# Vector engine schedule for finishing an attention tile: splitting the step and placing its parts among the score maxima

A Trainium2 kernel in raw Bass, reviewed for correctness before it was run.

## The reference

~~~python
import numpy as np
import jax
import jax.numpy as jnp
def _softmax(x, axis=-1):
    return jax.nn.softmax(x, axis=axis)
def _gelu(x):
    return jax.nn.gelu(x, approximate=True)
def _silu(x):
    return jax.nn.silu(x)
def _sigmoid(x):
    return jax.nn.sigmoid(x)
def _layernorm(x, axis=-1, eps=1e-05):
    m = jnp.mean(x, axis=axis, keepdims=True)
    v = jnp.var(x, axis=axis, keepdims=True)
    return (x - m) / jnp.sqrt(v + eps)
def _scatter_add(tgt, idx, src, axis=0):
    return tgt.at[idx].add(src)
def _segment_sum(src, seg, n):
    return jax.ops.segment_sum(src, seg, n)
kernel_name = 'mk_perceiver_d1_seqx_r8_b615aa'
def setup_inputs(seed: int=0):
    np.random.seed(seed)
    _w = jnp.asarray
    def _rec_inputs():
        import jax
        import jax.numpy as jnp
        _rk = jax.random.key(seed)
        x = -0.0002928 + 1 * jax.random.normal(jax.random.fold_in(_rk, 1), (32, 32, 128), jnp.float32)
        _lenS = 32 - jax.random.randint(jax.random.fold_in(_rk, 7), (32,), 0, max(1, 32 // 4) + 1, jnp.int32)
        _lenS2 = 257 - jax.random.randint(jax.random.fold_in(_rk, 8), (32,), 0, max(1, 257 // 4) + 1, jnp.int32)
        _ctx_1024P = jax.random.normal(jax.random.fold_in(_rk, 11), (32, 16, 128), jnp.float32)
        _ctx_1024c = jax.random.dirichlet(jax.random.fold_in(_rk, 511), 0.3 * jnp.ones((16,), jnp.float32), (32, 257))
        _ctx_1024t = jnp.einsum('bsk,bkd->bsd', _ctx_1024c, _ctx_1024P)
        _ctx_1024t = _ctx_1024t * jax.lax.rsqrt(jnp.mean(jnp.square(_ctx_1024t)) + 1e-12) * 0.953939
        ctx_1024 = 4.13588e-05 + 0.999923 * (_ctx_1024t + 0.3 * jax.random.normal(jax.random.fold_in(_rk, 611), (32, 257, 128), jnp.float32))
        return (x, ctx_1024)
    x, ctx_1024 = _rec_inputs()
    def _L0_xattn_setup():
        import jax, jax.numpy as jnp
        import numpy as np
        FEATURE_DIM = 128
        NUM_HEADS = 16
        HEAD_DIM = FEATURE_DIM // NUM_HEADS
        key = jax.random.key(seed)
        ks = jax.random.split(key, 11)
        B, SQ, SKV, D = (4, 128, 256, FEATURE_DIM)
        s = 1.0 / np.sqrt(D)
        return {'query': jax.random.normal(ks[0], (B, SQ, D), jnp.float32), 'key': jax.random.normal(ks[1], (B, SKV, D), jnp.float32), 'value': jax.random.normal(ks[2], (B, SKV, D), jnp.float32), 'wq': jax.random.normal(ks[3], (D, D), jnp.float32) * s, 'bq': jnp.zeros((D,), jnp.float32), 'wk': jax.random.normal(ks[4], (D, D), jnp.float32) * s, 'bk': jnp.zeros((D,), jnp.float32), 'wv': jax.random.normal(ks[5], (D, D), jnp.float32) * s, 'bv': jnp.zeros((D,), jnp.float32), 'wo': jax.random.normal(ks[6], (D, D), jnp.float32) * s, 'bo': jnp.zeros((D,), jnp.float32)}
    _L0_xattn_all = _L0_xattn_setup()
    _L0_xattn_in = {k: v for k, v in _L0_xattn_all.items() if k in ('wq', 'bq', 'wk', 'bk', 'wv', 'bv', 'wo', 'bo')}
    del _L0_xattn_all
    def _L0_attn_setup():
        import jax, jax.numpy as jnp
        import numpy as np
        B_, T_, D_ = (8, 512, 128)
        def _reference_tuple_inner(u, WA, WB, WAf, WBf, w1, w2, b, Wc):
            bsz, seq_len, _ = u.shape
            xf = jnp.concatenate([u[:, :1], jnp.einsum('btd,ed->bte', u[:, 1:], WB)], axis=1)
            xb = jnp.concatenate([jnp.einsum('btd,ed->bte', u[:, 1:], WBf), u[:, -1:]], axis=1)
            gamma = jax.nn.sigmoid(xf @ w1.T + xb @ w2.T + b)
            y = gamma * (xf + xb) + (1.0 - gamma) * u
            final_output = jax.nn.sigmoid(y @ Wc.T).reshape(bsz, seq_len)
            return (y, gamma, final_output)
        key = jax.random.key(seed)
        ks = jax.random.split(key, 9)
        s = 1.0 / np.sqrt(D_)
        return {'u': jax.random.normal(ks[0], (B_, T_, D_), dtype=jnp.float32), 'WA': jax.random.uniform(ks[1], (D_, D_), jnp.float32, -s, s), 'WB': jax.random.uniform(ks[2], (D_, D_), jnp.float32, -s, s), 'WAf': jax.random.uniform(ks[3], (D_, D_), jnp.float32, -s, s), 'WBf': jax.random.uniform(ks[4], (D_, D_), jnp.float32, -s, s), 'w1': jax.random.uniform(ks[5], (1, D_), jnp.float32, -s, s), 'w2': jax.random.uniform(ks[6], (1, D_), jnp.float32, -s, s), 'b': jnp.zeros((1,), dtype=jnp.float32), 'Wc': jax.random.uniform(ks[7], (1, D_), jnp.float32, -s, s)}
    _L0_attn_all = _L0_attn_setup()
    _L0_attn_in = {k: v for k, v in _L0_attn_all.items() if k in ('WA', 'WB', 'WAf', 'WBf', 'w1', 'w2', 'b', 'Wc')}
    del _L0_attn_all
    def _L0_ffn_setup():
        import jax, jax.numpy as jnp
        import numpy as np
        E = 8
        TOPK = 2
        D = 128
        F = 512
        B, S = (2, 64)
        def _gmm(x, W, expert_onehot):
            return jnp.einsum('te,td,edf->tf', expert_onehot, x, W)
        key = jax.random.key(seed)
        k1, k2, k3, k4, k5 = jax.random.split(key, 5)
        scale_d = 1.0 / np.sqrt(D)
        scale_f = 1.0 / np.sqrt(F)
        return {'inputs': jax.random.normal(k1, (B, S, D), jnp.float32), 'gate_kernel': jax.random.normal(k2, (D, E), jnp.float32) * scale_d, 'w0': jax.random.normal(k3, (E, D, F), jnp.float32) * scale_d, 'w1': jax.random.normal(k4, (E, D, F), jnp.float32) * scale_d, 'wo': jax.random.normal(k5, (E, F, D), jnp.float32) * scale_f}
    _L0_ffn_all = _L0_ffn_setup()
    _L0_ffn_in = {k: v for k, v in _L0_ffn_all.items() if k in ('gate_kernel', 'w0', 'w1', 'wo')}
    del _L0_ffn_all
    return {'x': x, 'ctx_1024': ctx_1024, 'L0_xattn_wq': _L0_xattn_in['wq'], 'L0_xattn_bq': _L0_xattn_in['bq'], 'L0_xattn_wk': _L0_xattn_in['wk'], 'L0_xattn_bk': _L0_xattn_in['bk'], 'L0_xattn_wv': _L0_xattn_in['wv'], 'L0_xattn_bv': _L0_xattn_in['bv'], 'L0_xattn_wo': _L0_xattn_in['wo'], 'L0_xattn_bo': _L0_xattn_in['bo'], 'L0_attn_WA': _L0_attn_in['WA'], 'L0_attn_WB': _L0_attn_in['WB'], 'L0_attn_WAf': _L0_attn_in['WAf'], 'L0_attn_WBf': _L0_attn_in['WBf'], 'L0_attn_w1': _L0_attn_in['w1'], 'L0_attn_w2': _L0_attn_in['w2'], 'L0_attn_b': _L0_attn_in['b'], 'L0_attn_Wc': _L0_attn_in['Wc'], 'L0_ffn_gate_kernel': _L0_ffn_in['gate_kernel'], 'L0_ffn_w0': _L0_ffn_in['w0'], 'L0_ffn_w1': _L0_ffn_in['w1'], 'L0_ffn_wo': _L0_ffn_in['wo']}
def reference(x, ctx_1024, L0_xattn_wq, L0_xattn_bq, L0_xattn_wk, L0_xattn_bk, L0_xattn_wv, L0_xattn_bv, L0_xattn_wo, L0_xattn_bo, L0_attn_WA, L0_attn_WB, L0_attn_WAf, L0_attn_WBf, L0_attn_w1, L0_attn_w2, L0_attn_b, L0_attn_Wc, L0_ffn_gate_kernel, L0_ffn_w0, L0_ffn_w1, L0_ffn_wo):
    import jax
    import jax.numpy as jnp
    def _L0_xattn_ref(query, key, value, wq, bq, wk, bk, wv, bv, wo, bo):
        import jax, jax.numpy as jnp
        import numpy as np
        FEATURE_DIM = 128
        NUM_HEADS = 16
        HEAD_DIM = FEATURE_DIM // NUM_HEADS
        B, SQ, D = query.shape
        H, HD = (NUM_HEADS, HEAD_DIM)
        q = (query @ wq.T + bq).reshape(B, SQ, H, HD).transpose(0, 2, 1, 3)
        k = (key @ wk.T + bk).reshape(B, -1, H, HD).transpose(0, 2, 1, 3)
        v = (value @ wv.T + bv).reshape(B, -1, H, HD).transpose(0, 2, 1, 3)
        scores = jnp.einsum('bhqd,bhkd->bhqk', q, k) / jnp.sqrt(jnp.asarray(HD, q.dtype))
        attn = jax.nn.softmax(scores, axis=-1)
        ctx = jnp.einsum('bhqk,bhkd->bhqd', attn, v)
        ctx = ctx.transpose(0, 2, 1, 3).reshape(B, SQ, D)
        return ctx @ wo.T + bo
    def _L0_attn_ref(u, WA, WB, WAf, WBf, w1, w2, b, Wc):
        import jax, jax.numpy as jnp
        import numpy as np
        B_, T_, D_ = (8, 512, 128)
        def _reference_tuple_inner(u, WA, WB, WAf, WBf, w1, w2, b, Wc):
            bsz, seq_len, _ = u.shape
            xf = jnp.concatenate([u[:, :1], jnp.einsum('btd,ed->bte', u[:, 1:], WB)], axis=1)
            xb = jnp.concatenate([jnp.einsum('btd,ed->bte', u[:, 1:], WBf), u[:, -1:]], axis=1)
            gamma = jax.nn.sigmoid(xf @ w1.T + xb @ w2.T + b)
            y = gamma * (xf + xb) + (1.0 - gamma) * u
            final_output = jax.nn.sigmoid(y @ Wc.T).reshape(bsz, seq_len)
            return (y, gamma, final_output)
        return _reference_tuple_inner(u, WA, WB, WAf, WBf, w1, w2, b, Wc)[0]
    def _L0_ffn_ref(inputs, gate_kernel, w0, w1, wo):
        import jax, jax.numpy as jnp
        import numpy as np
        E = 8
        TOPK = 2
        D = 128
        F = 512
        B, S = (2, 64)
        def _gmm(x, W, expert_onehot):
            return jnp.einsum('te,td,edf->tf', expert_onehot, x, W)
        dtype = inputs.dtype
        gate_logits = jnp.einsum('bsd,de->bse', inputs, gate_kernel)
        weights, selected_experts = jax.lax.top_k(gate_logits, TOPK)
        weights = jax.nn.softmax(weights.astype(jnp.float32), axis=-1).astype(dtype)
        inputs_2d = jnp.reshape(inputs, (-1, D))
        flat_sel = jnp.ravel(selected_experts)
        sort_idx = jnp.argsort(flat_sel)
        rep = jnp.repeat(inputs_2d, TOPK, axis=0)
        sorted_hidden = jnp.take(rep, sort_idx, axis=0)
        T = flat_sel.shape[0]
        group_sizes = jnp.zeros((E,), jnp.int32).at[flat_sel].add(1)
        expert_ids = jnp.repeat(jnp.arange(E), group_sizes, total_repeat_length=T)
        onehot = jax.nn.one_hot(expert_ids, E, dtype=dtype)
        layer_1 = _gmm(sorted_hidden, w0, onehot)
        layer_2 = _gmm(sorted_hidden, w1, onehot)
        intermediate = jax.nn.silu(layer_1) * layer_2
        layer_3 = _gmm(intermediate, wo, onehot)
        unsort = jnp.take(layer_3, jnp.argsort(sort_idx), axis=0)
        combined = unsort * jnp.ravel(weights)[:, None]
        out = jnp.sum(combined.reshape(-1, TOPK, D), axis=1)
        return out.reshape(inputs.shape).astype(dtype)
    x = x + _L0_xattn_ref(_layernorm(x, axis=-1), ctx_1024, ctx_1024, L0_xattn_wq, L0_xattn_bq, L0_xattn_wk, L0_xattn_bk, L0_xattn_wv, L0_xattn_bv, L0_xattn_wo, L0_xattn_bo)
    x = x + _L0_attn_ref(_layernorm(x, axis=-1), L0_attn_WA, L0_attn_WB, L0_attn_WAf, L0_attn_WBf, L0_attn_w1, L0_attn_w2, L0_attn_b, L0_attn_Wc)
    x = x + _L0_ffn_ref(_layernorm(x, axis=-1), L0_ffn_gate_kernel, L0_ffn_w0, L0_ffn_w1, L0_ffn_wo)
    return x
_drawn_inputs = setup_inputs
def setup_inputs(seed=0):
    import zlib
    import numpy as np
    out = dict(_drawn_inputs(seed))
    spreads = {'L0_xattn_bq': (0.0, 0.1),
     'L0_xattn_bk': (0.0, 0.1),
     'L0_xattn_bv': (0.0, 0.1),
     'L0_xattn_bo': (0.0, 0.1)}
    factors = {}
    for name, (base, spread) in spreads.items():
        noise = np.random.default_rng([zlib.crc32(name.encode()), seed]).standard_normal(out[name].shape)
        drawn = base * np.exp(spread * noise) if base else spread * noise
        out[name] = jnp.asarray(drawn.astype(out[name].dtype))
    for name, factor in factors.items():
        out[name] = (out[name] * factor).astype(out[name].dtype)
    return out
~~~

## The kernel before

This version passed the check below.

Parts that the change does not touch are left out, as marked.

~~~python
from contextlib import ExitStack
import concourse.bass as bass
from concourse import mybir
F32 = mybir.dt.float32
F32R = mybir.dt.float32r
BF16 = mybir.dt.bfloat16
I32 = mybir.dt.int32
U32 = mybir.dt.uint32
ALU = mybir.AluOpType
ACT = mybir.ActivationFunctionType
AX = mybir.AxisListType
B, SQ, D = 32, 32, 128
SKV = 257
KEYS = 256
H, HD = 16, 8
G, J = 4, 4
TOK = B * SQ
NT = TOK // 128
BPT = 128 // SQ
E, F, FC = 8, 512, 4
HALF = TOK // 2
HT = NT // 2
TOPK = 2
SLOT_TILES = (TOPK * TOK + E * 127) // 128
SLOT_BUFS = 6
Y_BUFS = 4
TABLE_ROWS = TOPK * TOK
ROW = D + 2
EPS = 1e-5
Q_SCALE = float(HD) ** -0.5
W_Q, W_K, W_V, W_O, W_B, W_BF = (slice(n * D, (n + 1) * D) for n in range(6))
V_BQ, V_BK, V_BV, V_W1, V_W2, V_B = (slice(n, n + 1) for n in range(6))
KV_BUFS, CTX_BUFS = 4, 3
HEAD_GROUPS = ((0, 1), (1, 4), (4, 8))
LATE_TILES = HEAD_GROUPS[2]
def build(nc, x, ctx_keys, ctx_last, weights, vectors, rows, gate, w01, wo, out):
    with ExitStack() as stack:
        def sb(name, shape, dt=F32):
            return stack.enter_context(nc.sbuf_tensor(name, shape, dt))
        def sem(name):
            return stack.enter_context(nc.semaphore(name))
# ... lines 42 to 131 left out
        planes = nc.dram_tensor("planes", (TOPK * TOK, D), F32).ap()
        table = nc.dram_tensor("table", (TABLE_ROWS + 1, ROW), F32).ap()
        bank = [stack.enter_context(nc.psum_tensor(f"bank{n}", [128, 512], F32)) for n in range(8)]
# ... lines 135 to 196 left out
        def late_step(b):
            i = LATE_TILES[0] + (b - 1) // 2
            if b < 1 or i >= LATE_TILES[1]:
                return None, None
            return ("turn", "queries")[(b - 1) % 2], i
        def slot_loads(s):
# ... lines 203 to 243 left out
        def _(pool):
# ... lines 245 to 258 left out
            def head_inverse_roots(n):
                pool.wait_ge(head_var, n + 1)
                t = slice(*HEAD_GROUPS[n])
                if n == 2:
                    pool.tensor_tensor(rstd[:, t], var_eps[:, t], minus_half[:, t], ALU.pow).then_inc(head_rstd, 1)
                else:
                    own(pool.tensor_tensor(rstd[:, t], var_eps[:, t], minus_half[:, t], ALU.pow))
                    pool.tensor_tensor(shift[:, t], minus_mean[:, t], rstd[:, t], ALU.mult).then_inc(head_shift, 1)
# ... lines 267 to 278 left out
            pool.wait_ge(vec_in, 16)
            pool.tensor_scalar(kv_bias[:, 0, :], kv_bias[:, 0, :], vec_sb[:, V_BK], None, ALU.add).then_inc(kv_bias_ready, 1)
            def expert_constants():
                own(pool.memset(head_rows[:], 1.0))
# ... lines 283 to 309 left out
            def side_constants():
# ... lines 311 to 314 left out
                pool.memset(turn_gate[2][:, D:D + 1], 0.0)
                pool.tensor_scalar(turn_gate[2][:, 0:D], ident[:], -1.0, None, ALU.mult).then_inc(turn_gate_ready, 1)
                pool.wait_ge(row_in, 16)
                for n in range(2):
# ... lines 319 to 325 left out
            def queries(i):
                if i >= 2:
                    pool.wait_ge(scores_done, G * BPT * (i - 1))
                if i < LATE_TILES[0]:
                    pool.wait_ge(head_q_ready, 1)
                else:
                    pool.wait_ge(late_q_ready, i - LATE_TILES[0] + 1)
                shape = [128, BPT, J, SQ]
# ... lines 334 to 360 left out
            for b in range(B + 2):
                if b + 2 < B:
                    last_key(b + 2)
                if 1 <= b <= B:
                    keep_last(b - 1)
                if b % BPT == 1 and b + BPT < B:
                    queries(b // BPT + 1)
                if b >= 2:
                    add_heads(b - 2)
                if b % BPT == 1 and b > BPT:
                    spread_scales(b // BPT - 1)
                if b == 4:
# ... lines 373 to 388 left out
            def gather(s):
                pool.indirect_dma_start(slot_sb[s % SLOT_BUFS][:], None, table,
                                        bass.IndirectOffsetOnAxis(slot_row[:, s:s + 1], 0)
                                        ).then_inc(slot_in[s % SLOT_BUFS], 16)
# ... lines 393 to 403 left out
            for s in range(SLOT_TILES):
                pool.wait_ge(y_ready, s + 1)
                pool.indirect_dma_start(
                    planes, bass.IndirectOffsetOnAxis(y_row[s % Y_BUFS][:], 0), y_sb[s % Y_BUFS][:], None,
                    bounds_check=last_row, oob_is_err=False).then_inc(y_stored[s % Y_BUFS], 16)
                if s + SLOT_BUFS < SLOT_TILES:
# ... lines 410 to 511 left out
        def _(pe):
# ... lines 513 to 533 left out
            def keys_values(b):
# ... lines 535 to 537 left out
                if b == 0:
                    pe.wait_ge(ctx_first_in, 16)
                else:
                    pe.wait_ge(ctx_in[i % CTX_BUFS], 16 * (i // CTX_BUFS + 1))
                ctx = ctx_sb[i % CTX_BUFS]
# ... lines 543 to 547 left out
            def scores(b):
                pe.wait_ge(kv_ready, b + 1)
                pe.wait_ge(k_last_ready, b + 1)
                if b < BPT:
                    pe.wait_ge(first_q_ready, b + 1)
                else:
                    pe.wait_ge(qbd_ready, b // BPT)
                for g in range(G):
# ... lines 556 to 574 left out
            def weigh_values(b):
                pe.wait_ge(pt0_ready, b + 1)
                pe.wait_ge(pt1_ready, b + 1)
                if b == 0:
                    pe.wait_ge(head_q_ready, 1)
                else:
                    pe.wait_ge(o_masked_ready, b)
                if b > BPT and b % BPT == 1:
                    pe.wait_ge(spread_read, b // BPT)
                step, i = late_step(b)
# ... lines 585 to 595 left out
                last.then_inc(pv_done, 1)
                if b >= BPT and b % BPT == 0:
                    spread(b // BPT - 1)
            pe.wait_ge(consts_ready, 1)
            keep_warm(10)
            head_turn(0, pt_bank[0])
            pe.wait_ge(w_in, 16)
            pe.wait_ge(last_in, 16)
            pe.matmul(s_bank[0][:, 0:B], w_sb[:, W_K], last_sb[:], start=True, stop=True)
            pe.matmul(s_bank[0][:, B:2 * B], w_sb[:, W_V], last_sb[:], start=True, stop=True).then_inc(kl_done, 1)
            keys_values(0)
            head_queries(0, pt_bank[1][:, 0:128])
            keep_warm(2)
            pe.wait_ge(kl_ready, 1)
            scores(0)
            keys_values(1)
            head_turn(1, o_bank)
            for b in range(B):
                if b + 1 < B:
                    scores(b + 1)
                if b + 2 < B:
                    keys_values(b + 2)
                turn_probs(b)
                if b >= 1:
                    weigh_values(b - 1)
                else:
                    head_queries(1, o_bank[:, 0:384])
            weigh_values(B - 1)
            def output_product(n):
                pe.wait_ge(att_ready, HT * (n + 1))
                for t in range(HT):
                    last = pe.matmul(bank[2 + n][:, tile(t)], att_ft[:, tile(HT * n + t)], w_sb[:, W_O],
                                     start=True, stop=True)
                last.then_inc(wo_done, 1)
            output_product(0)
            pe.wait_ge(o_masked_ready, B)
            spread(NT - 1)
            output_product(1)
            keep_clock_up(3, bank[6])
            for n in range(2):
                turn(1, n, norm_tok, bank[4 + n])
            for n in range(2):
                pe.wait_ge(norm_ft_ready[n], 1)
                for m in range(2):
                    pe.matmul(bank[2 * m + n][:], w_sb[:, (W_B, W_BF)[m]], norm_ft[:, half(n)],
                              start=True, stop=True).then_inc(mix_done, 1)
            pe.wait_ge(turn_gate_ready, 1)
            for n in range(2):
                pe.wait_ge(xf_ready, n + 1)
                pe.wait_ge(xb_ready, n + 1)
                pe.wait_ge(edges_ready, n + 1)
                for t in range(HT):
                    b = slice(BPT * (HT * n + t), BPT * (HT * n + t + 1))
                    tokens = (xf_ft[:, b, :].rearrange("p b q -> p (b q)"), xb_ft[:, b, :].rearrange("p b q -> p (b q)"),
                              norm_ft[:, tile(HT * n + t)])
                    for m in range(3):
                        last = pe.matmul(mixed(n, t), tokens[m], turn_gate[m][:], start=(m == 0), stop=(m == 2))
                last.then_inc(mix_turned, 1)
            pe.wait_ge(gate_in, 16)
            keep_clock_up(5, bank[3])
            for n in range(2):
                turn(2, n, rows_tok[:, :, 0, 0:D], bank[n])
            for n in range(2):
                pe.wait_ge(norm_ft_ready[n], 2)
                for t in range(HT):
                    last = pe.matmul(bank[2 + n][:, E * t:E * (t + 1)], norm_ft[:, tile(HT * n + t)], gate_sb[:],
                                     start=True, stop=True)
                last.then_inc(logits_done, 1)
            pe.wait_ge(chosen_ready, 1)
            pe.wait_ge(consts_ready, 10)
            for t in range(NT):
                last = pe.matmul(bank[7][:, 128:128 + E], ones[:], chosen[:, t, :], start=(t == 0),
                                 stop=(t == NT - 1))
            last.then_inc(ranks_done, 1)
            pe.matmul(bank[6][:, 0:NT * E], before[:], chosen[:].rearrange("p t e -> p (t e)"),
                      start=True, stop=False, skip_group_check=True)
            for t in range(1, NT):
                last = pe.matmul(bank[6][:, t * E:NT * E], ones[:],
                                 chosen[:, 0:NT - t, :].rearrange("p t e -> p (t e)"),
                                 start=False, stop=(t == NT - 1), skip_group_check=True)
            last.then_inc(ranks_done, 1)
            pe.wait_ge(row_in_tile_ready, 2)
            for n in range(TOPK * NT):
                if n % NT == 0:
                    pe.wait_ge(at_slot_ready, n // NT + 1)
                for part in range(2):
                    last = pe.matmul(bank[5][:, 0:SLOT_TILES], at_slot[:, n, :], row_in_tile[:, part, n, :],
                                     start=(n == 0 and part == 0), stop=(n == TOPK * NT - 1 and part == 1))
            last.then_inc(slot_row_done, 1)
            def turn_slots(s):
                pe.wait_ge(slot_in[s % SLOT_BUFS], slot_loads(s))
                if s >= 1:
                    pe.wait_ge(slot_ft_ready, s)
                pe.transpose(bank[7][:, 0:128], slot_sb[s % SLOT_BUFS][:, 0:D], ident[:]).then_inc(slot_turned, 1)
            def half_hidden(s, m):
                if m == 0:
                    pe.wait_ge(slot_ft_ready, s + 1)
                pe.wait_ge((gate_w_ready, up_w_ready)[m], s + 1)
                if s >= 2:
                    pe.wait_ge((silu_ready, hid_ready)[m], s - 1)
                for c in range(FC):
                    last = pe.matmul(bank[2 * m + s % 2][:, tile(c)], w01_now[s % 2][:, m, tile(c)], slot_ft[s % 2][:],
                                     start=True, stop=True)
                last.then_inc((gate_half_done, up_half_done)[m], 1)
            def project(s):
                pe.wait_ge(hid_ready, s + 1)
                if s >= 1:
                    pe.wait_ge(y_ready, s)
                for c in range(FC):
                    last = pe.matmul(bank[5][:, 0:D], hid_ft[s % 2][:, c, :],
                                     wo_sb[:, bass.ds(expert[s], 1), c, :].rearrange("p e d -> p (e d)"),
                                     start=(c == 0), stop=(c == FC - 1))
                last.then_inc(y_done, 1)
            pe.wait_ge(tile_expert_ready, 1)
            pe.wait_ge(expert_in, 32 * E)
            expert = {}
            def load_expert(s):
                expert[s] = pe.value_load(tile_expert[0:1, s:s + 1], min_val=0, max_val=E - 1)
            load_expert(0)
            turn_slots(0)
            for s in range(SLOT_TILES):
                half_hidden(s, 0)
                if s + 1 < SLOT_TILES:
                    load_expert(s + 1)
                if s + 1 < SLOT_TILES:
                    turn_slots(s + 1)
                half_hidden(s, 1)
                if s >= 1:
                    project(s - 1)
            project(SLOT_TILES - 1)
        @block.vector
        def _(dve):
            steps = [0]
            def own(ins):
                steps[0] += 1
                ins.then_inc(dve_step, 1)
                dve.wait_ge(dve_step, steps[0])
            def statistics(n, src):
                for t in range(HT * n, HT * (n + 1)):
                    last = dve.bn_stats(stats[:, t, :], src[:, t, :])
                own(last)
                for t in range(HT * n, HT * (n + 1)):
                    last = dve.bn_aggr(mean_var[:, t, :], stats[:, t, :])
                own(last)
                if n == 0:
                    dve.tensor_scalar(minus_mean[:], mean_var[:, 0:HT, 0], -1.0, None, ALU.mult)
                dve.tensor_scalar(var_eps[:, half_tiles(n)], mean_var[:, half_tiles(n), 1], EPS, None, ALU.add
                                  ).then_inc(var_ready, 1)
            def normalise(nth, src, dst):
                dve.wait_ge(rstd_ready, nth)
                for t in range(HT, NT):
                    last = dve.tensor_scalar(dst[:, t, :], src[:, t, :], mean_var[:, t, 0:1],
                                             rstd[:, t:t + 1], ALU.subtract, ALU.mult)
                last.then_inc(normed[1], 1)
            def features(nth, src_bank):
                dve.wait_ge(norm_turned, 2 * nth)
                dve.tensor_copy(norm_ft[:, half(1)], src_bank[:]).then_inc(norm_ft_ready[1], 1)
            def head_statistics(n):
                dve.wait_ge(x_in[min(n, 1)], 16)
                group = range(*HEAD_GROUPS[n])
                for t in group:
                    last = dve.bn_stats(stats[:, t, :], x_tok[:, t, :])
                own(last)
                for t in group:
                    last = dve.bn_aggr(mean_var[:, t, :], stats[:, t, :])
                own(last)
                t = slice(*HEAD_GROUPS[n])
                if n < 2:
                    dve.tensor_scalar(minus_mean[:, t], mean_var[:, t, 0], -1.0, None, ALU.mult)
                dve.tensor_scalar(var_eps[:, t], mean_var[:, t, 1], EPS, None, ALU.add).then_inc(head_var, 1)
            def head_normalise(n):
                dve.wait_ge(head_rstd, 1)
                for t in range(*HEAD_GROUPS[n]):
                    last = dve.tensor_scalar(norm_tok[:, t, :], x_tok[:, t, :], mean_var[:, t, 0:1],
                                             rstd[:, t:t + 1], ALU.subtract, ALU.mult)
                last.then_inc(head_normed[n], 1)
            def first_queries():
                dve.wait_ge(vec_in, 16)
                dve.wait_ge(masks_ready, 3)
                dve.wait_ge(head_q_done, 1)
                shape = [128, J, SQ]
                for k in range(BPT):
                    dve.scalar_tensor_tensor(
                        out=qbd_sb[0][:, k, :, :], in0=pt_bank[1][:, SQ * k:SQ * (k + 1)].unsqueeze(1).to_broadcast(shape),
                        scalar=vec_sb[:, V_BQ], in1=scaled_mask[:].unsqueeze(2).to_broadcast(shape),
                        op0=ALU.add, op1=ALU.mult).then_inc(first_q_ready, 1)
            def head_query_rows():
                dve.wait_ge(head_q_done, 2)
                dve.tensor_scalar(q_ft[:, 128:512], o_bank[:, 0:384], vec_sb[:, V_BQ], Q_SCALE, ALU.add, ALU.mult
                                  ).then_inc(head_q_ready, 1)
            head_statistics(0)
            head_statistics(1)
            dve.wait_ge(blocks_ready, 1)
            dve.tensor_reduce(head_mask[:], head_block[:].rearrange("p (g j) -> p j g", j=J), AX.X, ALU.add
                              ).then_inc(masks_ready, 1)
            dve.wait_ge(consts_ready, 1)
            dve.tensor_reduce(query_ident[:], ident[:].rearrange("p (j q) -> p q j", q=SQ), AX.X, ALU.add
                              ).then_inc(masks_ready, 1)
            dve.wait_ge(masks_ready, 2)
            dve.tensor_scalar(scaled_mask[:], head_mask[:], Q_SCALE, None, ALU.mult).then_inc(masks_ready, 1)
            first_queries()
            head_statistics(2)
            def maxima(b):
                for g in range(G):
                    dve.wait_ge(scores_done, G * b + g + 1)
                    dve.tensor_reduce(neg_max[b % 2][:, g:g + 1], s_bank[g][:, 0:SKV], AX.X, ALU.max,
                                      negate=True).then_inc(max_ready, 1)
            def keys_values(b):
                dve.wait_ge(kv_done, b + 1)
                if b >= KV_BUFS:
                    dve.wait_ge(pv_done, b - KV_BUFS + 1)
                dve.tensor_tensor(kv_sb[b % KV_BUFS][:, :, 0:KEYS], kv_bank[:].rearrange("p (s k) -> p s k", s=2), kv_bias[:],
                                  ALU.add).then_inc(kv_ready, 1)
            def take_output(b):
                dve.wait_ge(pv_done, b + 1)
                if b >= BPT and b % BPT == 0:
                    dve.wait_ge(spread_done, b // BPT)
                if b >= 2:
                    dve.wait_ge(o_added, b - 1)
                step, i = late_step(b)
                if step == "turn":
                    dve.tensor_copy(norm_ft[:, tile(i)], o_bank[:, 384:512]).then_inc(late_ft_ready, 1)
                elif step == "queries":
                    dve.tensor_scalar(q_ft[:, tile(i)], o_bank[:, 384:512], vec_sb[:, V_BQ], Q_SCALE, ALU.add, ALU.mult
                                      ).then_inc(late_q_ready, 1)
                shape = [128, J, SQ]
                dve.tensor_tensor(o_masked[b % 2][:], o_bank[:, 0:128].rearrange("p (j q) -> p j q", q=SQ),
                                  head_mask[:].unsqueeze(2).to_broadcast(shape), ALU.mult).then_inc(o_masked_ready, 1)
            def scale_tile(i):
                dve.wait_ge(last_kept, BPT * (i + 1))
                if i >= 1:
                    dve.wait_ge(scale_rows_ready, i)
                own(dve.reciprocal(scales[:, 0, :], sum_last[:, 0, BPT * i:BPT * (i + 1), :].rearrange("p k g -> p (k g)")))
                dve.tensor_tensor(scales[:, 1, :], scales[:, 0, :],
                                  sum_last[:, 1, BPT * i:BPT * (i + 1), :].rearrange("p k g -> p (k g)"), ALU.mult
                                  ).then_inc(scales_ready, 1)
            def finish_tile(i):
                dve.wait_ge(spread_done, i + 1)
                dve.wait_ge(kl_ready, 1)
                shape = [128, BPT, SQ]
                dve.tensor_tensor(last_part[:].rearrange("p (k q) -> p k q", q=SQ),
                                  o_bank[:, 256:384].rearrange("p (k q) -> p k q", q=SQ),
                                  v_last[:, BPT * i:BPT * (i + 1)].unsqueeze(2).to_broadcast(shape), ALU.mult)
                dve.wait_ge(o_added, BPT * (i + 1))
                dve.tensor_tensor(keys_part[:], o_bank[:, 128:256], o_ft[:, tile(i)], ALU.mult).then_inc(spread_read, 1)
                dve.wait_ge(spread_read, i + 1)
                dve.scalar_tensor_tensor(out=att_ft[:, tile(i)], in0=last_part[:], scalar=vec_sb[:, V_BV],
                                         in1=keys_part[:], op0=ALU.add, op1=ALU.add).then_inc(att_ready, 1)
            dve.wait_ge(kv_bias_ready, 1)
            keys_values(0)
            for b in range(B + 2):
                if b < B:
                    maxima(b)
                if b + 1 < B:
                    keys_values(b + 1)
                if b == 0:
                    head_normalise(2)
                elif b == 1:
                    head_query_rows()
                if b >= BPT and b % BPT == 0:
                    scale_tile(b // BPT - 1)
                if b >= 2:
                    take_output(b - 2)
                    if b - 2 >= BPT and (b - 2) % BPT == 0:
                        finish_tile((b - 2) // BPT - 1)
            finish_tile(NT - 1)
            dve.wait_ge(xbo_ready, 1)
            for n in range(2):
                dve.wait_ge(wo_done, n + 1)
                part = x1_tok[:, half_tiles(n), :].rearrange("p t d -> p (t d)")
                own(dve.tensor_tensor(part, bank[2 + n][:], part, ALU.add))
                statistics(n, x1_tok)
            normalise(1, x1_tok, norm_tok)
            features(1, bank[5])
            for n in range(2):
                dve.wait_ge(mix_done, 2 * n + 2)
                dve.tensor_copy(xb_ft[:, half_batches(n), 0:SQ - 1],
                                bank[2 + n][:].rearrange("p (b q) -> p b q", q=SQ)[:, :, 1:SQ]).then_inc(xb_ready, 1)
            for n in range(2):
                dve.wait_ge(gamma_ready, n + 1)
                dve.wait_ge(u_x1_ready, n + 1)
                for t in range(HT):
                    last = dve.scalar_tensor_tensor(out=x2_tok[:, HT * n + t, :], in0=mixed(n, t)[:, 0:D],
                                                    scalar=gamma[:, HT * n + t:HT * n + t + 1],
                                                    in1=u_x1[:, HT * n + t, :], op0=ALU.mult, op1=ALU.add)
                last.then_inc(x2_ready, 1)
                dve.wait_ge(x2_ready, n + 1)
                statistics(n, x2_tok)
            normalise(2, x2_tok, rows_tok[:, :, 0, 0:D])
            features(2, bank[1])
            for n in range(2):
                dve.wait_ge(logits_done, n + 1)
                logits = bank[2 + n][:, 0:HT * E].rearrange("p (t e) -> p t e", e=E)
                for t in range(HT * n, HT * (n + 1)):
                    last = dve.max(top[:, t, :], logits[:, t % HT, :])
                own(last)
                dve.tensor_tensor(top_d[:, half_tiles(n)], top[:, half_tiles(n), 0], top[:, half_tiles(n), 1],
                                  ALU.subtract).then_inc(top_ready, 1)
                for t in range(HT * n, HT * (n + 1)):
                    last = dve.max_index(top_at[:, t, :], top[:, t, :], logits[:, t % HT, :])
            own(last)
            dve.wait_ge(consts_ready, 10)
            te = [128, NT, E]
            for c in range(TOPK):
                last = dve.tensor_tensor(pick[:, c, :, :], expert_no[:].unsqueeze(1).to_broadcast(te),
                                         top_at[:, :, c:c + 1].to_broadcast(te), ALU.is_equal)
            own(last)
            dve.tensor_tensor(chosen[:], pick[:, 0, :, :], pick[:, 1, :, :], ALU.add).then_inc(chosen_ready, 1)
            ee = [128, E, E]
            dve.wait_ge(ranks_done, 1)
            own(dve.tensor_tensor(square[:], bank[7][:, 128:128 + E].unsqueeze(2).to_broadcast(ee),
                                  tile_starts[:].unsqueeze(1).to_broadcast(ee), ALU.is_gt))
            own(dve.tensor_reduce(n_tiles[:], square[:], AX.X, ALU.add))
            own(dve.tensor_tensor(square[:], n_tiles[:].unsqueeze(1).to_broadcast(ee), expert_before[:], ALU.mult))
            own(dve.tensor_reduce(first_tile[:], square[:], AX.X, ALU.add))
            dve.wait_ge(ranks_done, 2)
            own(dve.scalar_tensor_tensor(out=slot[:], in0=first_tile[:].unsqueeze(1).to_broadcast(te),
                                         scalar=128.0, in1=bank[6][:, 0:NT * E].rearrange("p (t e) -> p t e", e=E),
                                         op0=ALU.mult, op1=ALU.add))
            for c in range(TOPK):
                last = dve.tensor_tensor(pick[:, c, :, :], pick[:, c, :, :], slot[:], ALU.mult)
            own(last)
            own(dve.tensor_reduce(slot_of[:], pick[:], AX.X, ALU.add))
            own(dve.tensor_copy(slot_at[:], slot_of[:]))
            dve.tensor_scalar(slot_tile[:], slot_at[:], 7, None, ALU.logical_shift_right)
            own(dve.tensor_scalar(slot_in_tile[:], slot_at[:], 127, None, ALU.bitwise_and))
            ne = [128, TOPK, NT, SLOT_TILES]
            dve.tensor_tensor(in_tile[:], slot_tile[:].unsqueeze(3).to_broadcast(ne),
                              tile_no[:].unsqueeze(1).unsqueeze(1).to_broadcast(ne), ALU.is_equal).then_inc(in_tile_ready, 1)
            for c in range(TOPK):
                shape = [128, NT, 128]
                dve.tensor_tensor(at_slot[:, NT * c:NT * (c + 1), :], slot_in_tile[:, c, :].unsqueeze(2).to_broadcast(shape),
                                  slot_nos[:].unsqueeze(1).to_broadcast(shape), ALU.is_equal).then_inc(at_slot_ready, 1)
            dve.wait_ge(slot_row_done, 1)
            dve.tensor_scalar(slot_row[:], bank[5][:, 0:SLOT_TILES], -1.0, float(TABLE_ROWS), ALU.mult, ALU.add
                              ).then_inc(slot_row_ready, 1)
            se = [1, SLOT_TILES, E]
            own(dve.tensor_tensor(end_tile[:], first_tile[:], n_tiles[:], ALU.add))
            own(dve.tensor_tensor(tile_after[:], tile_no[0:1, 0:SLOT_TILES].unsqueeze(2).to_broadcast(se),
                                  end_tile[0:1, :].unsqueeze(1).to_broadcast(se), ALU.is_ge))
            own(dve.tensor_reduce(tile_expert_f[:], tile_after[:], AX.X, ALU.add))
            dve.tensor_scalar(tile_expert[:], tile_expert_f[:], float(E - 1), None, ALU.min
                              ).then_inc(tile_expert_ready, 1)
            def keep_meta(s):
                dve.wait_ge(slot_in[s % SLOT_BUFS], slot_loads(s))
                dve.tensor_copy(slot_meta[:, s, :], slot_sb[s % SLOT_BUFS][:, D:ROW]).then_inc(meta_kept, 1)
            def up_weights(s):
                expert = dve.value_load(tile_expert[0:1, s:s + 1], min_val=0, max_val=E - 1)
                if s >= 2:
                    dve.wait_ge(up_half_done, s - 1)
                dve.tensor_copy(w01_now[s % 2][:, 1, :], w01_sb[:, bass.ds(expert, 1), 1, :].rearrange("p e f -> p (e f)")
                                ).then_inc(up_w_ready, 1)
            def weigh_output(s):
                dve.wait_ge(y_done, s + 1)
                dve.wait_ge(meta_kept, s + 1)
                if s >= Y_BUFS:
                    dve.wait_ge(y_stored[s % Y_BUFS], y_stores(s - Y_BUFS))
                dve.tensor_copy(y_row[s % Y_BUFS][:], slot_meta[:, s, 1:2])
                dve.tensor_scalar(y_sb[s % Y_BUFS][:], bank[5][:, 0:D], slot_meta[:, s, 0:1], None,
                                  ALU.mult).then_inc(y_ready, 1)
            dve.wait_ge(expert_in, 32 * E)
            dve.wait_ge(tile_expert_ready, 1)
            up_weights(0)
            keep_meta(0)
            for s in range(SLOT_TILES):
                if s + 1 < SLOT_TILES:
                    keep_meta(s + 1)
                    up_weights(s + 1)
                dve.wait_ge(silu_ready, s + 1)
                dve.wait_ge(up_half_done, s + 1)
                if s >= 2:
                    dve.wait_ge(y_done, s - 1)
                dve.tensor_tensor(hid_ft[s % 2][:].rearrange("p c r -> p (c r)"), silu_sb[s % 2][:], bank[2 + s % 2][:],
                                  ALU.mult).then_inc(hid_ready, 1)
                if s >= 1:
                    weigh_output(s - 1)
            weigh_output(SLOT_TILES - 1)
            for n in range(2):
                t = half_tiles(n)
                dve.wait_ge(plane_in[TOPK * n], 16)
                dve.tensor_tensor(planes_sb[:, 0, t, :], planes_sb[:, 0, t, :], x2_tok[:, t, :], ALU.add
                                  ).then_inc(first_added, 1)
                dve.wait_ge(first_added, n + 1)
                dve.wait_ge(plane_in[TOPK * n + 1], 16)
                dve.tensor_tensor(planes_sb[:, 1, t, :], planes_sb[:, 1, t, :], planes_sb[:, 0, t, :], ALU.add
                                  ).then_inc(sum_ready, 1)
def kernel(**inputs):
    import numpy as np
    import concourse.bacc as bacc
    from concourse.bass_utils import run_bass_kernel_spmd
    a = {name: np.asarray(value) for name, value in inputs.items()}
    ctx = a["ctx_1024"].transpose(2, 0, 1)
    arrays = {
        "x": a["x"].reshape(TOK, D),
        "ctx_keys": ctx[:, :, 0:KEYS],
        "ctx_last": ctx[:, :, KEYS],
        "weights": np.concatenate([a["L0_xattn_wq"].T, a["L0_xattn_wk"].T, a["L0_xattn_wv"].T,
                                   a["L0_xattn_wo"].T, a["L0_attn_WB"].T, a["L0_attn_WBf"].T], axis=1),
        "vectors": np.stack([a["L0_xattn_bq"], a["L0_xattn_bk"], a["L0_xattn_bv"], a["L0_attn_w1"][0], a["L0_attn_w2"][0],
                             np.broadcast_to(a["L0_attn_b"], (D,))], axis=1),
        "rows": a["L0_xattn_bo"].reshape(1, D),
        "gate": a["L0_ffn_gate_kernel"],
        "w01": np.stack([a["L0_ffn_w0"], a["L0_ffn_w1"]], axis=2),
        "wo": a["L0_ffn_wo"].reshape(E, FC, 128, D).transpose(0, 2, 1, 3),
    }
    arrays = {name: np.ascontiguousarray(value) for name, value in arrays.items()}
    nc = bacc.Bacc("TRN2", target_bir_lowering=False, num_devices=1)
    args = [nc.dram_tensor(name, v.shape, mybir.dt.from_np(v.dtype), kind="ExternalInput").ap()
            for name, v in arrays.items()]
    out = nc.dram_tensor("out", (TOK, D), F32, kind="ExternalOutput").ap()
    build(nc, *args, out)
    result = run_bass_kernel_spmd(nc, [arrays], core_ids=[0])
    return result.results[0]["out"].reshape(B, SQ, D)
~~~

## The change

The Vector engine's per-tile attention finish is split into three pieces: scaling the last key's contribution, scaling the other keys' sum, and the final add of the value bias. For tiles 0 to 6 the two scaling pieces are placed between the four score-maximum reductions of a later batch. They then fill the time in which the Vector engine would wait for the next score group. The final add follows that batch's key/value evacuation, and the last tile still runs all three pieces after the loop.

~~~diff
--- before.py
+++ after.py
@@ -794,13 +794,17 @@
             dve.wait_ge(masks_ready, 2)
             dve.tensor_scalar(scaled_mask[:], head_mask[:], Q_SCALE, None, ALU.mult).then_inc(masks_ready, 1)
             first_queries()
             head_statistics(2)
-            def maxima(b):
+            def maxima(b, finished=None):
                 for g in range(G):
                     dve.wait_ge(scores_done, G * b + g + 1)
                     dve.tensor_reduce(neg_max[b % 2][:, g:g + 1], s_bank[g][:, 0:SKV], AX.X, ALU.max,
                                       negate=True).then_inc(max_ready, 1)
+                    if finished is not None and g == 0:
+                        scale_last(finished)
+                    if finished is not None and g == 2:
+                        scale_keys(finished)
             def keys_values(b):
                 dve.wait_ge(kv_done, b + 1)
                 if b >= KV_BUFS:
                     dve.wait_ge(pv_done, b - KV_BUFS + 1)
@@ -828,37 +832,42 @@
                 own(dve.reciprocal(scales[:, 0, :], sum_last[:, 0, BPT * i:BPT * (i + 1), :].rearrange("p k g -> p (k g)")))
                 dve.tensor_tensor(scales[:, 1, :], scales[:, 0, :],
                                   sum_last[:, 1, BPT * i:BPT * (i + 1), :].rearrange("p k g -> p (k g)"), ALU.mult
                                   ).then_inc(scales_ready, 1)
-            def finish_tile(i):
+            def scale_last(i):
                 dve.wait_ge(spread_done, i + 1)
                 dve.wait_ge(kl_ready, 1)
                 shape = [128, BPT, SQ]
                 dve.tensor_tensor(last_part[:].rearrange("p (k q) -> p k q", q=SQ),
                                   o_bank[:, 256:384].rearrange("p (k q) -> p k q", q=SQ),
                                   v_last[:, BPT * i:BPT * (i + 1)].unsqueeze(2).to_broadcast(shape), ALU.mult)
+            def scale_keys(i):
                 dve.wait_ge(o_added, BPT * (i + 1))
                 dve.tensor_tensor(keys_part[:], o_bank[:, 128:256], o_ft[:, tile(i)], ALU.mult).then_inc(spread_read, 1)
+            def finish_tile(i):
                 dve.wait_ge(spread_read, i + 1)
                 dve.scalar_tensor_tensor(out=att_ft[:, tile(i)], in0=last_part[:], scalar=vec_sb[:, V_BV],
                                          in1=keys_part[:], op0=ALU.add, op1=ALU.add).then_inc(att_ready, 1)
             dve.wait_ge(kv_bias_ready, 1)
             keys_values(0)
             for b in range(B + 2):
+                finished = b // BPT - 1 if b % BPT == 3 and BPT <= b < B else None
                 if b < B:
-                    maxima(b)
+                    maxima(b, finished)
                 if b + 1 < B:
                     keys_values(b + 1)
+                if finished is not None:
+                    finish_tile(finished)
                 if b == 0:
                     head_normalise(2)
                 elif b == 1:
                     head_query_rows()
                 if b >= BPT and b % BPT == 0:
                     scale_tile(b // BPT - 1)
                 if b >= 2:
                     take_output(b - 2)
-                    if b - 2 >= BPT and (b - 2) % BPT == 0:
-                        finish_tile((b - 2) // BPT - 1)
+            scale_last(NT - 1)
+            scale_keys(NT - 1)
             finish_tile(NT - 1)
             dve.wait_ge(xbo_ready, 1)
             for n in range(2):
                 dve.wait_ge(wo_done, n + 1)
~~~

## The check

The check is the build for the chip, then a run in the instruction-level simulator with its race detector on. The run must end, and the outputs must be finite and agree with the reference within bounds. The ways it can end:

A. it passes
B. a data race: two accesses to the same memory (SBUF, PSUM or DRAM) that nothing orders, a PSUM bank conflict among them
C. a semaphore race: a wait that different increments can meet, or an increment or clear that is not ordered with a wait and can change what the wait sees
D. deadlock or hang: instructions wait on each other for ever, whether the build finds the cycle, the simulator stops, or the run times out
E. NaN or inf turns up in an output or on the way
F. wrong values: finite, but they differ from the reference by more than the check allows
G. a read of memory that was never written or still holds another tile's data, or an access out of bounds
H. the build refuses the kernel: no space, an operand or instruction that the hardware rules do not allow, or a check of the builder such as low-precision accumulation
I. the chip stops the program with an error

## The review, before the run

**Tile coverage.** `finished = b // BPT - 1 if b % BPT == 3 and BPT <= b < B` gives b = 7, 11, ..., 31 and tiles 0 to 6. Trip b = 3 is excluded by `BPT <= b`. Tile 7 runs after the loop. `spread_read` and `att_ready` therefore still reach 8, one increment per tile, in tile order. The nested functions are defined before the loop first calls `maxima`, so the late name lookup is sound.

**Deadlock, the riskiest point.** `spread_read` is now raised inside `maxima(4i+7)`, where it was formerly raised after `take_output(4i+4)`. The Tensor engine blocks on it in `weigh_values(4i+5)` through `pe.wait_ge(spread_read, b // BPT)`.

Take i = 0. `weigh_values(5)` runs in Tensor trip 6, after `scores(7)`, `keys_values(8)` and `turn_probs(6)`. To reach `scale_keys(0)` the Vector engine needs `scores_done >= 31`, which comes from `scores(7)`, issued earlier in that same trip.

`scores(7)` needs `kv_ready >= 8`, given by Vector trip 6, and `k_last_ready >= 8`, given by `last_key(7)` in Pool trip 5. Reuse of the score banks should need only the exponentials of batch 6, and their maxima are already done. Nothing in this chain needs `weigh_values(5)`. The first Vector wait that does is `take_output(5)` with `pv_done >= 6`, which follows `scale_keys(0)` in program order.

At the far end, i = 6 sits in `maxima(31)`. `scores(31)` precedes `weigh_values(29)` in Tensor trip 30, and that call waits for `spread_read >= 7`. The order holds.

**Waits inside the pieces.** `scale_last(0)` waits for `spread_done >= 1`, already met by `take_output(4)` in trip 6. `scale_keys(0)` waits for `o_added >= 4`, which is `add_heads(3)` in Pool trip 5. That call comes before `spread_scales(0)` in the same Pool trip, and `spread(0)` uses the result of `spread_scales(0)`. Neither wait closes a loop.

**`o_bank`.** The reads of columns 128:256 and 256:384 now happen one trip later. The next Tensor write into this bank after `spread(i)` is `weigh_values(4i+5)`, held by `spread_read`. The increment sits on the second read, and the engine completes in order, so it covers `scale_last` as well. Between these points the Tensor engine writes only the score, key/value and probability banks. `spread(7)` follows `weigh_values(29)` and `o_masked_ready >= 32`, so it cannot overwrite tile 6 early. No bank collision or early overwrite appears.

**`last_part` and `keys_part`.** Both are single buffers written and read by the Vector engine. `dve.wait_ge(spread_read, i + 1)` still stands before the final add and covers both writes. Tile i+1 writes them four trips later, after the `own(...)` wait in `scale_tile(i+1)` at b = 4i+8. For tile 7 that is `scale_tile(7)` at b = 32. The reuse is ordered.

**Other buffers.** `o_ft[:, tile(i)]` and `att_ft[:, tile(i)]` have a slice per tile. `neg_max` is ordered as before through the scores, and the `max_ready` counts are unchanged. `keys_values(8)` keeps its own `pv_done >= 5` wait. `take_output(5)` keeps its own `o_added >= 4` wait, so it did not lean on the moved one.

**Consumers.** `output_product(0)` waits for `att_ready >= 4`, given by tile 3 at b = 19. `output_product(1)` waits for 8, given after the loop. Both are reachable.

**Semaphore uniqueness.** In the code shown, `spread_read` is raised only by the Vector engine, in program order.

**Legality and numerics.** Operands, shapes, dtypes and operation order within a tile are identical. Each multiply has one PSUM input.

**Least trust.** The weakest place is the chain from `maxima(4i+7)` to `weigh_values(4i+5)`, because the Scalar engine's loop and the inner waits of `scores` are not shown. A hidden wait there on `pv_done` of batch 4i+5 would close a cycle. With double-buffered probabilities and scores issued ahead, no such wait is needed.

Chances: A 93%, B 2%, C 1%, D 3%, E 0%, F 0.5%, G 0.3%, H 0.2%, I 0%.

Forecast: A.

## The result

The version passed the check. It also gave the right result on a Trainium2 chip.

## An earlier try

An earlier version of this change deadlocked:

~~~text
DeadlockException: Deadlock detected!
simulate(): machine quiescent with 21 timeline(s) still parked — deadlock:
  core 0 I-2027: parked on SemWait { wait: SyncWait { sync_type: semaphore, id: 149, ant_name: Some("spread_read"), wait_mode: sem_ge_imm, wait_value: Some(1), wait_reg: None }, receive_overhead_ns: 12 }
  core 0 I-227: parked on SemWait { wait: SyncWait { sync_type: semaphore, id: 142, ant_name: Some("o_masked_ready"), wait_mode: sem_ge_imm, wait_value: Some(6), wait_reg: None }, receive_overhead_ns: 35 }
  core 0 I-229: parked on DeviceAcquire { device: Engine { engine: Pool, component: WAIT_STAGE }, role: OTHER, parts: DeviceParts { mask: 65535, mode: 0 } }
  core 0 I-231: parked on DeviceAcquire { device: Engine { engine: Pool, component: WAIT_STAGE }, role: OTHER, parts: DeviceParts { mask: 65535, mode: 0 } }
  core 0 I-233: parked on DeviceAcquire { device: Engine { engine: Pool, component: WAIT_STAGE }, role: OTHER, parts: DeviceParts { mask: 65535, mode: 0 } }
  core 0 I-235: parked on DeviceAcquire { device: Engine { engine: Pool, component: WAIT_STAGE }, role: OTHER, parts: DeviceParts { mask: 65535, mode: 0 } }
[cut]
~~~

From that version to this one:

~~~diff
--- before.py
+++ after.py
@@ -844,19 +844,19 @@
                 dve.wait_ge(o_added, BPT * (i + 1))
                 dve.tensor_tensor(keys_part[:], o_bank[:, 128:256], o_ft[:, tile(i)], ALU.mult).then_inc(spread_read, 1)
             def finish_tile(i):
                 dve.wait_ge(spread_read, i + 1)
                 dve.scalar_tensor_tensor(out=att_ft[:, tile(i)], in0=last_part[:], scalar=vec_sb[:, V_BV],
                                          in1=keys_part[:], op0=ALU.add, op1=ALU.add).then_inc(att_ready, 1)
             dve.wait_ge(kv_bias_ready, 1)
             keys_values(0)
             for b in range(B + 2):
-                finished = b // BPT - 2 if b % BPT == 3 and 2 * BPT <= b < B else None
+                finished = b // BPT - 1 if b % BPT == 3 and BPT <= b < B else None
                 if b < B:
                     maxima(b, finished)
                 if b + 1 < B:
                     keys_values(b + 1)
                 if finished is not None:
                     finish_tile(finished)
                 if b == 0:
                     head_normalise(2)
                 elif b == 1:
~~~

## Which parts matter

Each of these was run through the same check:

- the change without its part at lines 803 to 803 (from `def keys_values(b):`) of the kernel before: deadlocked ("DeadlockException: Deadlock detected! / simulate(): machine quiescent with 22 timeline(s) still parked — deadlock: /   core 0 I-2027: parked on SemWait { wait: SyncWait { sync_type: semaphore, id: 149, ant_name: Some("spread_read"), wait_mode: sem_ge_imm, wait_value: Some(1), wait_reg: None }, receive_overhead_ns: 12 }")

## Why

**Deadlock was the riskiest place, and the earlier try fell into it.** The Tensor engine's trip b runs `scores(b + 1)`, `keys_values(b + 2)`, `turn_probs(b)`, `weigh_values(b - 1)`. In `weigh_values(4i+5)`, which is Tensor trip 4i+6, `pe.wait_ge(spread_read, b // BPT)` asks for i + 1. The Vector engine raises that count in `scale_keys(i)`.

In this version `scale_keys(i)` sits in `maxima(4i+7)` after group 2. For i = 0 it needs `scores_done` at 31. `scores(7)` is issued in Tensor trip 6, ahead of `weigh_values(5)` in the same trip. On the Vector side, the first wait that needs `weigh_values(5)` is `dve.wait_ge(pv_done, b + 1)` in `take_output(5)`, later in Vector trip 7 than `scale_keys(0)`. Each side reaches its increment before its blocking wait.

The earlier try used `b // BPT - 2` with `2 * BPT <= b < B`, so tile 0 came at b = 11. The Tensor engine stops in trip 6, at `weigh_values(5)`, waiting for `spread_read` 1. The Vector engine stops in trip 7, at `take_output(5)`, waiting for `pv_done` 6, which only `weigh_values(5)` raises. `scale_keys(0)` lies four Vector trips further on, so neither side moves.

The log fits this count. It shows I-2027 parked on `spread_read` 1 and I-227 on `o_masked_ready` 6, which is the sixth `take_output`. The log does not name I-2027's engine. The Vector engine's own wait for that value, in `finish_tile(0)`, lies beyond the point where it stopped, so of the waits printed the Tensor engine's is the one that fits.

By the same order there is no whole trip to spare; the increment could still move only within Vector trip 4i+7, ahead of `take_output(4i+5)`. `scores(4i+8)` belongs to Tensor trip 4i+7, after `weigh_values(4i+5)`. A placement one batch later would close the same cycle; that was not run.

**Coverage of tiles.** b = 7, 11, ..., 31 gives tiles 0 to 6, and tile 7 follows the loop. The earlier formula gave only tiles 0 to 5. Tile 6 would have been missing, so `weigh_values(29)` would have waited for 7 against 6 increments. The first deadlock came before that could show, and it was not run alone.

**The calls inside `maxima`.** With the two calls left out, the kernel deadlocked on `spread_read` 1 again. `finish_tile(0)` in Vector trip 7 and `weigh_values(5)` in Tensor trip 6 both wait for that value. The only increment left is after the loop. This run shows that the calls are needed, but it does not test their position.

**Reuse of `o_bank`.** The reads of columns 128:384 now fall in Vector trip 4i+7 instead of 4i+6. The `spread_read` wait precedes the writes of `weigh_values(4i+5)`. The increment is on the second of the two reads, so it covers the first as well. A weaker wait could have allowed a collision; that was not run.

**`last_part` and `keys_part`.** `dve.wait_ge(spread_read, i + 1)` stands before the final add. The next writer, `scale_last(i+1)`, comes after the `own(dve.reciprocal(...))` wait in `scale_tile(i+1)` at b = 4i+8.

**Not settled.** No run varied the placement of `scale_last` on its own, or of `finish_tile`. The Scalar engine's code and several loop bodies are left out, so their freedom from a closing wait rests on the passing run.

## On a chip

The Trainium skill's page on PSUM says that the chip neither arbitrates nor stalls when two engines meet in one bank and quadrant, so the `spread_read` wait must hold at any timing. This version also gave the right result on a Trainium2 chip; a chip run under other timings is not shown.

## The review in hindsight

The review forecast a pass and was right. The deciding step was its count for tile 0: `scale_keys(0)` needs `scores_done` at 31, `scores(7)` comes before `weigh_values(5)` in Tensor trip 6, and "The first Vector wait that does is `take_output(5)` with `pv_done >= 6`, which follows `scale_keys(0)` in program order."

It also named the chain from `maxima(4i+7)` to `weigh_values(4i+5)` as the place of least trust. The earlier try deadlocked at the same `spread_read` wait in `weigh_values(5)`, but with `scale_keys(0)` placed in `maxima(11)` and through the printed `pv_done` wait of `take_output(5)`, not through a hidden wait of the kind the review feared.

The list of covered tiles, 0 to 6 in the loop and 7 after it, was the second useful count, since the earlier formula would have skipped tile 6. The review stopped at "The order holds" and did not add that the chosen trip is the last that works. That is an omission rather than an error.

## What to carry to other kernels

When an increment is moved to a later trip of a pipelined loop, write out both engines' trips in code order. Check that the increment comes before the first wait, on its own engine, that needs the blocked engine to go on. Count the last trip that still works, because here the pass used exactly that trip and a placement four trips later deadlocked. When a tile index is computed from the trip number, list every index it yields, since a shifted formula can also leave a tile out, and a deadlock may hide that.
